# A change to a kernel

A Trainium2 kernel in raw Bass. Each change is traced through the code before it is run; then its result is given, and at the end why.

## The inputs

From the reference program:

~~~python
kernel_name = 'mk_adaln_ffn_d1_seqx_r4_7113fd'
_drawn_inputs = setup_inputs
def setup_inputs(seed: int=0):
    np.random.seed(seed)
    _w = jnp.asarray
    def _rec_inputs():
        import jax
        import jax.numpy as jnp
        _rk = jax.random.key(seed)
        x = -0.000125 + 0.9999 * jax.random.normal(jax.random.fold_in(_rk, 1), (128, 64, 256), jnp.float32)
        _lenS = 64 - jax.random.randint(jax.random.fold_in(_rk, 7), (128,), 0, max(1, 64 // 4) + 1, jnp.int32)
        _lenS2 = 64 - jax.random.randint(jax.random.fold_in(_rk, 8), (128,), 0, max(1, 64 // 4) + 1, jnp.int32)
        cond_1024 = -0.00493535 + 1.00056 * jax.random.normal(jax.random.fold_in(_rk, 11), (128, 256), jnp.float32)
        return (x, cond_1024)
    x, cond_1024 = _rec_inputs()
    def _L0_cond_setup():
        import jax, jax.numpy as jnp
        import numpy as np
        import math
        N, T, D, H = (64, 128, 256, 256)
        key = jax.random.key(seed)
        k1, k2, k3, k4 = jax.random.split(key, 4)
        x = jax.random.normal(k1, (N, T, D), dtype=jnp.float32)
        h0 = jax.random.normal(k2, (N, H), dtype=jnp.float32)
        Wx = jax.random.normal(k3, (D, H), dtype=jnp.float32) / math.sqrt(D)
        Wh = jax.random.normal(k4, (H, H), dtype=jnp.float32) / math.sqrt(H)
        b = jnp.zeros((H,), dtype=jnp.float32)
        return {'x': x, 'h0': h0, 'Wx': Wx, 'Wh': Wh, 'b': b}
    _L0_cond_all = _L0_cond_setup()
    _L0_cond_in = {k: v for k, v in _L0_cond_all.items() if k in ('Wx', 'Wh', 'b')}
    del _L0_cond_all
    def _L0_ffn_setup():
        import jax, jax.numpy as jnp
        import numpy as np
        B, S, D, E = (2, 512, 256, 8)
        key = jax.random.key(seed)
        ks = jax.random.split(key, 5)
        x = jax.random.normal(ks[0], (B, S, D), dtype=jnp.float32)
        router_w = jax.random.normal(ks[1], (E, D), dtype=jnp.float32) * 0.02
        router_b = jnp.zeros((E,), dtype=jnp.float32)
        expert_w = jax.random.normal(ks[2], (E, D, D), dtype=jnp.float32) * 0.02
        expert_b = jnp.zeros((E, D), dtype=jnp.float32)
        return {'x': x, 'router_w': router_w, 'router_b': router_b, 'expert_w': expert_w, 'expert_b': expert_b}
    _L0_ffn_all = _L0_ffn_setup()
    _L0_ffn_in = {k: v for k, v in _L0_ffn_all.items() if k in ('router_w', 'router_b', 'expert_w', 'expert_b')}
    del _L0_ffn_all
    return {'x': x, 'cond_1024': cond_1024, 'L0_cond_Wx': _L0_cond_in['Wx'], 'L0_cond_Wh': _L0_cond_in['Wh'], 'L0_cond_b': _L0_cond_in['b'], 'L0_ffn_router_w': _L0_ffn_in['router_w'], 'L0_ffn_router_b': _L0_ffn_in['router_b'], 'L0_ffn_expert_w': _L0_ffn_in['expert_w'], 'L0_ffn_expert_b': _L0_ffn_in['expert_b']}
def setup_inputs(seed=0):
    import zlib
    import numpy as np
    out = dict(_drawn_inputs(seed))
    spreads = {'L0_cond_b': (0.0, 0.426),
     'L0_ffn_router_b': (0.0, 0.286),
     'L0_ffn_expert_b': (0.0, 0.457)}
    factors = {'cond_1024': 7.126}
    for name, (base, spread) in spreads.items():
        noise = np.random.default_rng([zlib.crc32(name.encode()), seed]).standard_normal(out[name].shape)
        drawn = base * np.exp(spread * noise) if base else spread * noise
        out[name] = jnp.asarray(drawn.astype(out[name].dtype))
    for name, factor in factors.items():
        out[name] = (out[name] * factor).astype(out[name].dtype)
    return out
~~~

## The kernel

This version passes the check below. Parts that the changes do not touch are left out, as marked.

~~~python
from contextlib import ExitStack
import concourse.bass as bass
from concourse import mybir
F32 = mybir.dt.float32
F32R = mybir.dt.float32r
BF16 = mybir.dt.bfloat16
U32 = mybir.dt.uint32
ALU = mybir.AluOpType
ACT = mybir.ActivationFunctionType
AX = mybir.AxisListType
P = 128
T = 64
D = 256
KC = D // P
E = 8
NTOK = P * T
GS = 4
NG = T // GS
GW = GS * P
NB = 4
NI = NG // NB
CAP = NTOK + P
ROWS = E * CAP
LW = P + E
COL_L, COL_H1, COL_X = P, LW, LW + P
# ... lines 26 to 32 stand in the diff
    return not (isinstance(i, int) and i == 0)
def adaln_moe_kernel(nc, xT, x, cT, Wx, Wh, b, rwT, rb, weT, be, out):
    ctx = ExitStack()
    with ctx:
        def sb(name, shape, dt=F32):
            return ctx.enter_context(nc.sbuf_tensor(name, shape, dt))
        def ps(name, shape, dt=F32):
            return ctx.enter_context(nc.psum_tensor(name, shape, dt))
        def sem(name):
            return ctx.enter_context(nc.semaphore(name))
        srt = nc.dram_tensor("sorted_rows", [ROWS, RW], F32).ap()
        out_rows = out.rearrange("n t d -> (n t) d")
        wx = sb("wx", [P, KC, D])
        wx_hi = sb("wx_hi", [P, KC, D], F32R)
        wx_lo = sb("wx_lo", [P, KC, D], F32R)
        wh = sb("wh", [P, KC, D])
        bias = sb("bias", [P, KC])
        idr = sb("idr", [P, 2 * LW])
        rb_bc = sb("rb_bc", [P, GS, E])
        we = sb("we", [P, KC, E * D])
        we_hi = [sb(f"we_hi{k}", [P, E * D], F32R) for k in range(KC)]
        we_lo = [sb(f"we_lo{k}", [P, E * D], F32R) for k in range(KC)]
        be2 = sb("be2", [2, E * D])
        be_hi = sb("be_hi", [2, E * D], F32R)
        be_t = sb("be_t", [2, E * D])
        be_parts = sb("be_parts", [2, E * D], F32R)
        ones2 = sb("ones2", [2, P], F32R)
        tri = sb("tri", [P, P], BF16)
        ones = sb("ones", [P, P], BF16)
# ... lines 62 to 67 stand in the diff
        x_first = sb("x_first", [P, KC, GW])
        xg = [sb(f"xg{i}", [P, KC, GW]) for i in range(2)]
        x_hi = [sb(f"x_hi{i}", [P, KC, GW], F32R) for i in range(2)]
        x_lo = [sb(f"x_lo{i}", [P, KC, GW], F32R) for i in range(2)]
        h0 = sb("h0", [P, KC, P])
        hT = [sb(f"hT{i}", [P, KC, P]) for i in range(GS)]
        rows = [sb(f"rows{i}", [P, GS, RW]) for i in range(NB)]
        lg = sb("lg", [P, GS, E])
        mx = sb("mx", [P, GS])
        dl = sb("dl", [P, GS, E])
        ex = sb("ex", [P, GS, E])
        sm = sb("sm", [P, GS])
        sf = sb("sf", [P, GS])
        ea = sb("ea", [P, GS, E])
        ei = sb("ei", [P, GS])
        oh = sb("oh", [P, GS, E], BF16)
        oh_sum = sb("oh_sum", [P, E])
        cum = sb("cum", [P, E], BF16)
        region = sb("region", [P, GS])
        rs = sb("rs", [P, GS, E])
        slot = [sb(f"slot{i}", [P, GS], U32) for i in range(NB)]
        filler = sb("filler", [P, RW])
        frac = sb("frac", [P, E])
        scan = [sb(f"scan{i}", [P, E // 2 + E]) for i in range(4)]
        cex = sb("cex", [P, E])
# ... lines 93 to 98 stand in the diff
        tile_cols = sb("tile_cols", [P, 2])
        tab = sb("tab", [2, NT], U32)
        tile_in = [sb(f"tile_in{i}", [P, RW]) for i in range(RB)]
        tile_id = [sb(f"tile_id{i}", [P, 1], U32) for i in range(RB)]
        tile_out = [sb(f"tile_out{i}", [P, D]) for i in range(RB)]
        hs_hi = [sb(f"hs_hi{i}", [P, KC, P], F32R) for i in range(RP)]
        hs_lo = [sb(f"hs_lo{i}", [P, KC, P], F32R) for i in range(RP)]
        pre = [[ps(f"pre{i}{j}", [P, GW]) for j in range(KC)] for i in range(2)]
        ptr = [ps(f"ptr{i}", [P, 512]) for i in range(2)]
# ... lines 108 to 117 stand in the diff
        wx_in = sem("wx_in")
        wh_in = sem("wh_in")
        b_in = sem("b_in")
        r_in = sem("r_in")
        be_in = sem("be_in")
        x_first_in = sem("x_first_in")
        x_rest_in = sem("x_rest_in")
        we_in = sem("we_in")
        xg_in = [sem(f"xg_in{i}") for i in range(2)]
        xn_in = [sem(f"xn_in{i}") for i in range(NB)]
        consts = sem("consts")
        warm_ready = sem("warm_ready")
        g_chain = sem("g_chain")
        pool_go = sem("pool_go")
        v_chain = sem("v_chain")
        w_ready = sem("w_ready")
        split_ready = sem("split_ready")
        wx_done = sem("wx_done")
        pre_ready = sem("pre_ready")
        h_ready = sem("h_ready")
        tr_ready = sem("tr_ready")
        hn_ready = sem("hn_ready")
        d_ready = sem("d_ready")
        e_ready = sem("e_ready")
        oh_ready = sem("oh_ready")
        rank_ready = sem("rank_ready")
        slots_ready = sem("slots_ready")
        scat = [sem(f"scat{i}") for i in range(NB)]
# ... lines 146 to 151 stand in the diff
        h_chain = sem("h_chain")
        tabc_ready = sem("tabc_ready")
        tabp_ready = sem("tabp_ready")
        tab_ready = sem("tab_ready")
        t_in = [sem(f"t_in{i}") for i in range(RB)]
        t_tr = [sem(f"t_tr{i}") for i in range(RP)]
        t_hi = [sem(f"t_hi{i}") for i in range(RP)]
        t_lo = [sem(f"t_lo{i}") for i in range(RP)]
        t_y = [sem(f"t_y{i}") for i in range(RP)]
        t_o = [sem(f"t_o{i}") for i in range(RB)]
        t_out = [sem(f"t_out{i}") for i in range(RB)]
        def routed(i, bs, half):
            g = NB * i + bs
            return (g, 0, GS) if half is None else (g + half, half * GS // 2, GS // 2)
        block = ctx.enter_context(nc.Block())
        def column(eng, n, i, most):
            return nc.values_load_multi_w_load_instructions(
                tab[n:n + 1, bass.ds(i * RB, RB)], engines=[eng.engine], min_val=0, max_val=most,
                skip_runtime_bounds_check_because="the table holds nothing else")[1]
        @block.sync
        def _(sp):
            def load_group(i, bs):
                if later(i) or bs > 2:
                    sp.wait_ge(split_ready, NB * i + bs - 2)
                sp.dma_start(xg[bs % 2][:, :, :].rearrange("p k n -> p (k n)"),
                             xT[NB * i + bs, :, :]).then_inc(xg_in[bs % 2], 16)
            def load_rows(i, bs):
                if later(i):
                    sp.wait_ge(scat[bs], i * (16 * GS))
                sp.dma_start(rows[bs][:, :, COL_X:COL_X + D],
                             x[:, bass.ds((NB * i + bs) * GS, GS), :]).then_inc(xn_in[bs], 16)
            first = xT[0, :, :].rearrange("p (k n) -> p k n", k=KC)
            sp.dma_start(x_first[:, :, 0:P], first[:, :, 0:P]).then_inc(x_first_in, 16)
            sp.dma_start(h0[:, :, :].rearrange("p k n -> p (k n)"), cT).then_inc(wh_in, 16)
            sp.dma_start(x_first[:, :, P:GW], first[:, :, P:GW]).then_inc(x_rest_in, 16)
            load_group(0, 1)
            load_rows(0, 0)
            def body(i):
                for bs in range(0 if later(i) else 2, NB):
                    load_group(i, bs)
                    load_rows(*((i, bs - 1) if bs else (i - 1, NB - 1)))
                    if not later(i):
                        sp.wait_ge(consts, 1)
                        for e in range((bs - 2) * E // 2, (bs - 1) * E // 2):
                            sp.dma_start(srt[e * CAP:e * CAP + P, :], filler[:, :]).then_inc(filled, 16)
            body(0)
            with sp.Fori(1, NI) as i:
                body(i)
            load_rows(NI - 1, NB - 1)
# ... lines 201 to 207 stand in the diff
                    if later(i):
# ... lines 209 to 214 stand in the diff
        def _(pool):
            pool.memset(warm[:, 0:1], 0.0).then_inc(warm_ready, 1)
            pool.memset(idr[:, 0:P], 0.0).then_inc(g_chain, 1)
            pool.memset(idr[:, 2 * LW - P:2 * LW], 0.0).then_inc(g_chain, 1)
            pool.memset(tri[:, :], 1.0).then_inc(g_chain, 1)
            pool.memset(filler[:, :], 0.0).then_inc(g_chain, 1)
            pool.memset(ones[:, :], 1.0)
            pool.memset(ones2[:, :].bitcast(F32), 1.0)
            pool.memset(cum[:, :], 1.0)
            for bs in range(NB):
                pool.memset(rows[bs][:, :, COL_ID + 1:RW], 0.0)
            pool.iota(e_m8[:, :, :], pattern=[[0, GS], [1, E]], base=-E, channel_multiplier=0,
                      allow_small_or_imprecise_dtypes=True)
            pool.iota(pid[:, :], pattern=[[0, 1]], base=0, channel_multiplier=1,
                      allow_small_or_imprecise_dtypes=True)
# ... lines 230 to 235 stand in the diff
            pool.iota(ids[:, :], pattern=[[1, T]], base=0, channel_multiplier=T)
            pool.wait_ge(g_chain, 4)
            pool.iota(filler[:, COL_ID:COL_ID + 1].bitcast(U32), pattern=[[0, 1]], base=NTOK, channel_multiplier=0)
            for at in (0, 2 * LW - P):
                pool.affine_select(out=idr[:, at:at + P], in_=idr[:, at:at + P], compare_op=ALU.not_equal, fill=1.0,
                                   base=0, pattern=[[-1, P]], channel_multiplier=1)
            pool.affine_select(out=tri[:, :], in_=tri[:, :], compare_op=ALU.is_gt, fill=0.0,
                               base=0, pattern=[[1, P]], channel_multiplier=-1).then_inc(consts, 1)
            def scatter(i, bs, half=None):
                r, s0, n = routed(i, bs, half)
                pool.wait_ge(slots_ready, r + 1)
                pool.wait_ge(hn_ready, (NB * i + bs) * GS + s0 + n)
                pool.wait_ge(xn_in[bs], i * 16 + 16)
                pool.sem_inc(pool_go, 1)
                for s in range(s0, s0 + n):
                    pool.indirect_dma_start(
                        out=srt[:, :], out_offset=bass.IndirectOffsetOnAxis(ap=slot[bs][:, s:s + 1], axis=0),
                        in_=rows[bs][:, s, :], in_offset=None).then_inc(scat[bs], 16)
            with pool.Fori(0, NI - 1) as i:
                for bs in range(NB):
                    scatter(i, bs)
            for bs in range(NB - 1):
                scatter(NI - 1, bs)
            for half in range(2):
                scatter(NI - 1, NB - 1, half)
            last_token = pool.to_reg(NTOK - 1)
            with pool.Fori(0, NT // RB) as i:
                for q in range(RB):
                    pool.wait_ge(t_o[q], i + 1)
                    pool.sem_inc(pool_go, 1)
                    pool.indirect_dma_start(
                        out=out_rows, out_offset=bass.IndirectOffsetOnAxis(ap=tile_id[q][:, 0:1], axis=0),
                        in_=tile_out[q][:, :], in_offset=None,
                        bounds_check=last_token, oob_is_err=False).then_inc(t_out[q], 16)
            for q in range(RB):
                pool.wait_ge(t_out[q], 16 * (NT // RB))
        @block.scalar
        def _(act):
# ... lines 274 to 278 left out
            act.dma_start(idr[:, P:P + KC * E], rwT).then_inc(r_in, 16)
            act.dma_start(rb_bc[:, :, :], bass.AP(tensor=rb.tensor, offset=rb.offset,
                                                  ap=[[0, P], [0, GS], [1, E]])).then_inc(r_in, 16)
            act.dma_start(be2[:, :], bass.AP(tensor=be.tensor, offset=be.offset,
                                             ap=[[0, 2], [1, E * D]])).then_inc(be_in, 16)
# ... lines 284 to 291 left out
            def store_h(i, bs, s):
                t = NB * GS * i + GS * bs + s
                if s == 0 and later(i):
                    act.wait_ge(scat[bs], i * (16 * GS))
                act.wait_ge(tr_ready, t + 1)
                nc.scalar.copy(rows[bs][:, s, 0:COL_X], ptr[s % 2][:, 0:COL_X]).then_inc(hn_ready, 1)
            def exps(i, bs, half=None):
                r, s0, n = routed(i, bs, half)
                act.wait_ge(d_ready, r + 1)
                nc.scalar.activation(ex[:, s0:s0 + n, :], dl[:, s0:s0 + n, :], ACT.Exp).then_inc(e_ready, 1)
            def body(i):
                for bs in range(NB):
                    last = (i, bs - 1) if bs else (i - 1, NB - 1)
                    for s in range(GS):
# ... lines 306 to 308 left out
                        elif bs or later(i):
                            store_h(*last, GS - 1)
                        if s == 1 and (bs or later(i)):
                            exps(*last)
            body(0)
            with act.Fori(1, NI) as i:
                body(i)
            exps(NI - 1, NB - 1, 0)
            store_h(NI - 1, NB - 1, GS - 1)
            exps(NI - 1, NB - 1, 1)
            def tiles(i):
                for q in range(RB):
                    qp, n = q % RP, RB // RP * i + q // RP
                    act.wait_ge(t_tr[qp], n + 1)
                    if q >= RP or later(i):
                        act.wait_ge(t_y[qp], n)
                    nc.scalar.copy(hs_hi[qp][:, :, :].rearrange("p k n -> p (k n)"), pt2[qp][:, 0:D]).then_inc(t_hi[qp], 1)
            tiles(0)
            with act.Fori(1, NT // RB) as i:
                tiles(i)
# ... lines 329 to 331 left out
        def _(dve):
            V = nc.vector
            dve.wait_ge(wx_in, 16)
            V.tensor_copy(wx_hi[:, :, :], wx[:, :, :]).then_inc(w_ready, 1)
            dve.wait_ge(w_ready, 1)
            V.tensor_tensor(wx_lo[:, :, :], wx[:, :, :], wx_hi[:, :, :].bitcast(F32), ALU.subtract).then_inc(w_ready, 1)
            def split(i, bs):
# ... lines 339 to 341 left out
                if later(i) or bs > 2:
# ... lines 343 to 345 left out
                V.tensor_tensor(x_lo[ring][:, :, :], xg[ring][:, :, :], x_hi[ring][:, :, :].bitcast(F32),
                                ALU.subtract).then_inc(split_ready, 1)
            def route_choose(i, bs, half=None):
                r, s0, n = routed(i, bs, half)
                c = RK * r
                at = slice(s0, s0 + n)
                def over_e(a):
                    return a[:, at].rearrange("p (s o) -> p s o", o=1).to_broadcast([P, n, E])
                dve.wait_ge(hn_ready, (NB * i + bs) * GS + s0 + n)
                V.tensor_tensor(lg[:, at, :], rows[bs][:, at, COL_L:COL_L + E], rb_bc[:, at, :], ALU.add).then_inc(v_chain, 1)
                dve.wait_ge(v_chain, c + 1)
                V.reduce_max(mx[:, at], lg[:, at, :], AX.X).then_inc(v_chain, 1)
                dve.wait_ge(v_chain, c + 2)
                V.tensor_tensor(dl[:, at, :], lg[:, at, :], over_e(mx), ALU.subtract).then_inc(d_ready, 1)
                dve.wait_ge(d_ready, r + 1)
                V.scalar_tensor_tensor(out=ea[:, at, :], in0=dl[:, at, :], scalar=0.0, in1=e_m8[:, at, :],
                                       op0=ALU.is_ge, op1=ALU.mult).then_inc(v_chain, 1)
                dve.wait_ge(v_chain, c + 3)
                V.tensor_reduce(ei[:, at], ea[:, at, :], AX.X, ALU.min).then_inc(v_chain, 1)
                dve.wait_ge(v_chain, c + 4)
                V.tensor_tensor(oh[:, at, :], e_m8[:, at, :], over_e(ei), ALU.is_equal).then_inc(oh_ready, 1)
                if half != 1:
                    dve.wait_ge(oh_ready, r + 1)
                    V.tensor_reduce(oh_sum[:, :], oh[:, at, :].rearrange("p s e -> p e s"), AX.X,
                                    ALU.add).then_inc(sum_ready, 1)
            def route_place(i, bs, half=None):
                r, s0, n = routed(i, bs, half)
                c = RK * r + CHOOSE
                at = slice(s0, s0 + n)
                V.tensor_scalar(region[:, at], ei[:, at], float(CAP), float(E * CAP), ALU.mult, ALU.add)
                dve.wait_ge(rank_ready, r + 1)
                V.tensor_tensor(rs[:, at, :], p_rank[:, at, :], oh[:, at, :], ALU.mult).then_inc(v_chain, 1)
                if half != 1:
                    dve.wait_ge(sum_ready, r + 1)
                    if later(i) or bs:
                        dve.wait_ge(cum_ready, r)
                    V.tensor_tensor(cum[:, :], cum[:, :], oh_sum[:, :], ALU.add).then_inc(cum_ready, 1)
                dve.wait_ge(v_chain, c + 1)
                V.reduce_sum(sf[:, at], rs[:, at, :], AX.X)
                dve.wait_ge(e_ready, r + 1)
                V.reduce_sum(sm[:, at], ex[:, at, :], AX.X).then_inc(v_chain, 1)
                dve.wait_ge(v_chain, c + 2)
                if later(i) and not half:
                    dve.wait_ge(scat[bs], i * (16 * GS))
                V.tensor_tensor(slot[bs][:, at], region[:, at], sf[:, at], ALU.add)
                V.reciprocal(rows[bs][:, at, COL_W], sm[:, at])
                V.tensor_copy(rows[bs][:, at, COL_ID].bitcast(U32),
# ... lines 393 to 402 stand in the diff
                        split(i + 1, bs + 2 - NB)
                    if not later(i):
                        split_bias() if bs == 0 else split_experts(bs - 1)
                    elif last and bs == 0:
                        split_experts(NB - 1)
            def split_bias():
                dve.wait_ge(be_in, 16)
                V.tensor_copy(be_hi[:, :], be2[:, :])
                V.tensor_scalar(be_t[:, :], be2[:, :], pid[0:2, 0:1], None, ALU.mult).then_inc(w_ready, 1)
                dve.wait_ge(w_ready, 3)
                V.scalar_tensor_tensor(out=be_parts[:, :], in0=be_hi[:, :].bitcast(F32), scalar=sgn[:, 0:1],
                                       in1=be_t[:, :], op0=ALU.mult, op1=ALU.add).then_inc(w_ready, 1)
            def split_experts(n):
                k, at = divmod(n * (KC * E * D // NB), E * D)
                cols = slice(at, at + KC * E * D // NB)
                if n == 0:
                    dve.wait_ge(we_in, 16)
                V.tensor_copy(we_hi[k][:, cols], we[:, k, cols]).then_inc(we_ready, 1)
# ... lines 421 to 426 stand in the diff
            body(0)
            with dve.Fori(1, NI - 1) as i:
                body(i)
            body(NI - 1, last=True)
# ... lines 431 to 462 stand in the diff
                    dve.wait_ge(t_y[qp], n)
                dve.wait_ge(t_hi[qp], n + 1)
# ... lines 465 to 487 stand in the diff
            def project_first(s):
                cols = slice(s * P, (s + 1) * P)
                for j in range(KC):
                    for k in range(KC):
                        mm(acc(0, 0, s, j), wx[:, k, j * P:(j + 1) * P], x_first[:, k, cols],
                           start=(k == 0), stop=False, skip_group_check=True)
            def project(ring, s):
                j, k = s // KC, s % KC
                cols = slice(j * P, (j + 1) * P)
                mm(pre[ring][j][:, :], wx_hi[:, k, cols], x_hi[ring][:, k, :], start=(k == 0), stop=False, skip_group_check=True)
                mm(pre[ring][j][:, :], wx_lo[:, k, cols], x_hi[ring][:, k, :], start=False, stop=False, skip_group_check=True)
                last = mm(pre[ring][j][:, :], wx_hi[:, k, cols], x_lo[ring][:, k, :], start=False, stop=False, skip_group_check=True)
                if s == GS - 1:
                    last.then_inc(wx_done, 1)
            def recur(i, bs, s, first=False):
                t = NB * GS * i + GS * bs + s
                old = h0 if first else hT[(s - 1) % GS]
                for j in range(KC):
                    for k in range(KC):
                        if j == 0 and not first:
                            pe.wait_ge(h_ready, KC * t - 1 + k)
                        last = mm(acc(i, bs, s, j), wh[:, k, j * P:(j + 1) * P], old[:, k, :],
                                  start=False, stop=(k == KC - 1), skip_group_check=True)
                    last.then_inc(pre_ready, 1)
            def after(i, bs, s):
                t = NB * GS * i + GS * bs + s
                if later(i) or bs or s > 1:
                    pe.wait_ge(hn_ready, t - 1)
                for k in range(KC):
# ... lines 517 to 526 stand in the diff
                       oh[:, s, :].rearrange("p (o e) -> p o e", o=1).to_broadcast([P, end - 1 - s, E]),
                       start=False, stop=False, skip_group_check=True)
                if later(i) or bs:
                    pe.wait_ge(cum_ready, r)
                mm(p_rank[:, s0:end, :], ones[:, :], cum[:, :].rearrange("p (o e) -> p o e", o=1).to_broadcast([P, n, E]),
                   start=False, stop=True, skip_group_check=True).then_inc(rank_ready, 1)
            def body(i, last=False):
                for bs in range(NB):
                    before = (i, bs - 1) if bs else (i - 1, NB - 1)
                    started = bs > 0 or later(i)
                    for s in range(GS):
                        recur(i, bs, s, first=not started and s == 0)
                        late = last and bs == NB - 1
                        if late and s == 2:
                            rank(*before)
                        if not started and s + 1 < GS:
                            if s == 0:
                                pe.wait_ge(x_rest_in, 16)
                            project_first(s + 1)
                        if s:
                            if not started and s == 1:
                                pe.wait_ge(consts, 1)
                                pe.wait_ge(r_in, 32)
                            after(i, bs, s - 1)
                        elif started:
                            after(*before, GS - 1)
                        if not (last and bs == NB - 1):
                            if s == 0:
# ... lines 555 to 561 stand in the diff
            pe.wait_ge(wh_in, 32)
            body(0)
            with pe.Fori(1, NI - 1) as i:
                body(i)
            body(NI - 1, last=True)
# ... lines 567 to 582 stand in the diff
                if q >= RP or later(i):
                    pe.wait_ge(t_lo[qp], n)
                for k in range(KC):
                    last = nc.tensor.transpose(pt2[qp][:, k * P:(k + 1) * P], tile_in[q][:, k * LW:k * LW + P], idr[:, 0:P])
                last.then_inc(t_tr[qp], 1)
            def product(i, q, at):
                qp, n = q % RP, RB // RP * i + q // RP
                cols = bass.ds(at, D)
                if q >= RP:
                    pe.wait_ge(t_o[q - RP], i + 1)
                elif later(i):
                    pe.wait_ge(t_o[q + RP], i)
                mm(py[qp][:, 0:D], ones2[:, :], be_parts[:, cols], start=True, stop=False, skip_group_check=True)
                pe.wait_ge(t_hi[qp], n + 1)
                for k in range(KC):
                    mm(py[qp][:, 0:D], hs_hi[qp][:, k, :], we_hi[k][:, cols], start=False, stop=False, skip_group_check=True)
                    mm(py[qp][:, 0:D], hs_hi[qp][:, k, :], we_lo[k][:, cols], start=False, stop=False, skip_group_check=True)
                pe.wait_ge(t_lo[qp], n + 1)
                for k in range(KC):
# ... lines 602 to 617 stand in the diff
    import concourse.bacc as bacc
    from concourse.bass_utils import run_bass_kernel_spmd
    def chunks(a):
        a = np.asarray(a)
        return np.ascontiguousarray(a.reshape(KC, P, -1).transpose(1, 0, 2).reshape(P, -1))
    x = np.ascontiguousarray(x)
    xT = np.ascontiguousarray(x.reshape(P, NG, GS, KC, P).transpose(1, 4, 3, 2, 0).reshape(NG, P, KC * GW))
    arrays = {
        "xT": xT,
        "x": x,
        "cT": chunks(np.asarray(cond_1024).T),
        "Wx": chunks(L0_cond_Wx),
        "Wh": chunks(L0_cond_Wh),
        "b": chunks(np.asarray(L0_cond_b).reshape(D, 1)),
        "rwT": chunks(np.asarray(L0_ffn_router_w).T),
        "rb": np.ascontiguousarray(L0_ffn_router_b).reshape(1, E),
        "weT": chunks(np.asarray(L0_ffn_expert_w).transpose(2, 0, 1).reshape(D, E * D)),
        "be": np.ascontiguousarray(L0_ffn_expert_b).reshape(1, E * D),
    }
    nc = bacc.Bacc("TRN2", target_bir_lowering=False, num_devices=1)
    args = [nc.dram_tensor(n, a.shape, mybir.dt.from_np(a.dtype), kind="ExternalInput").ap() for n, a in arrays.items()]
    out = nc.dram_tensor("out", (P, T, D), F32, kind="ExternalOutput").ap()
# ... lines 640 to 642 left out
~~~

## The check

Each version is built for the chip and then run in the instruction-level simulator with its race detector on. The run must end, and the outputs must be finite and agree with the reference within bounds. A version can fail by a data race, a semaphore race, a deadlock, NaN or inf, wrong values, a read of memory that it has not written, or a refusal by the build. The simulator fills memory that was never written with NaN and refuses most reads of bytes that still belong to an earlier tile.

## Change 1, to the kernel above

~~~diff
--- before.py
+++ after.py
@@ -26,7 +26,7 @@
 COL_W, COL_ID = COL_X + D, COL_X + D + 1
 RW = 2 * D + 16
 NT = NTOK // P + E
-ROUND = 8388608.0
+ROUND = 1.5 * 2.0 ** 23
 RB = 8
 RP = 4
 def later(i):
@@ -62,6 +62,8 @@
         e_m8 = sb("e_m8", [P, GS, E])
         pid = sb("pid", [P, 1])
         tile_back = sb("tile_back", [P, E])
+        tile_on = sb("tile_on", [P, E])
+        first_row = sb("first_row", [P, E])
         warm = sb("warm", [P, 2])
         sgn = sb("sgn", [2, 1])
         ids = sb("ids", [P, T], U32)
@@ -93,6 +95,15 @@
         inl = sb("inl", [P, E])
         inr = sb("inr", [P, E])
         back = sb("back", [P, E])
+        done = sb("done", [P, E])
+        done_half = sb("done_half", [P, E])
+        cin8 = sb("cin8", [P, E])
+        todo_row = sb("todo_row", [P, E])
+        gap = sb("gap", [P, E])
+        prod2 = sb("prod2", [P, E])
+        over = sb("over", [P, 1])
+        over_at = sb("over_at", [NT, NT], BF16)
+        skip = sb("skip", [P, NT - RB], U32)
         at_row = sb("at_row", [P, E])
         prod = sb("prod", [P, E])
         inl_sum = sb("inl_sum", [P, 1])
@@ -108,10 +119,12 @@
         pcn = ps("pcn", [P, 512])
         prk = ps("prk", [P, 512])
         p_rank = prk[:, 0:GS * E].rearrange("p (s e) -> p s e", s=GS)
-        p_cnt = pcn[:, 64:64 + E]
-        p_tab = pcn[0:2, 128:128 + NT]
-        py = [pre[0][0], pre[0][1], pre[1][0], pre[1][1]]
-        pt2 = [ptr[0], ptr[1], pcn, prk]
+        p_early = prk[:, 64:64 + E]
+        p_cnt = prk[:, 72:72 + E]
+        p_tab = prk[0:2, 128:128 + NT]
+        p_over = prk[:, 256:256 + NT - RB]
+        pt2 = [pre[1][0], pre[1][1], ptr[0], ptr[1]]
+        py = [pre[0][0], pre[0][1], pcn, prk]
         def acc(i, bs, s, j):
             bank = (pcn, prk)[j] if bs == 0 and s % 2 and not later(i) else pre[bs % 2][j]
             return bank[:, s * P:(s + 1) * P]
@@ -146,6 +159,9 @@
         sum_ready = sem("sum_ready")
         cum_ready = sem("cum_ready")
         cnt_ready = sem("cnt_ready")
+        over_ready = sem("over_ready")
+        overp_ready = sem("overp_ready")
+        skip_ready = sem("skip_ready")
         filled = sem("filled")
         we_ready = sem("we_ready")
         hi_ready = sem("hi_ready")
@@ -201,7 +217,7 @@
             sp.wait_ge(filled, 16 * E)
             sp.wait_ge(tab_ready, 1)
             for bs in range(NB):
-                sp.wait_ge(scat[bs], NI * 16 * GS)
+                sp.wait_ge(scat[bs], (NI - 1) * 16 * GS)
             def tiles(i):
                 starts = column(sp, 0, i, ROWS - P)
                 for q in range(RB):
@@ -209,6 +225,9 @@
                         sp.wait_ge(t_o[q], i)
                     sp.dma_start(tile_in[q][:, :], srt[bass.ds(starts[q], P), :]).then_inc(t_in[q], 16)
             tiles(0)
+            sp.wait_ge(tab_ready, 2)
+            for bs in range(NB):
+                sp.wait_ge(scat[bs], NI * 16 * GS)
             with sp.Fori(1, NT // RB) as i:
                 tiles(i)
         @block.gpsimd
@@ -230,6 +249,10 @@
             pool.iota(sgn[:, :], pattern=[[0, 1]], base=1, channel_multiplier=-2,
                       allow_small_or_imprecise_dtypes=True)
             pool.iota(tile_back[:, :], pattern=[[CAP, E]], base=-P, channel_multiplier=-P,
+                      allow_small_or_imprecise_dtypes=True)
+            pool.iota(first_row[:, :], pattern=[[CAP, E]], base=P, channel_multiplier=0,
+                      allow_small_or_imprecise_dtypes=True)
+            pool.iota(tile_on[:, :], pattern=[[CAP, E]], base=P, channel_multiplier=P,
                       allow_small_or_imprecise_dtypes=True)
             for a in scan:
                 pool.memset(a[:, 0:E // 2], 0.0)
@@ -393,10 +416,15 @@
                               ids[:, bass.ds((NB * i + bs) * GS + s0, n)]).then_inc(slots_ready, 1)
             def body(i, last=False):
                 for bs in range(NB):
+                    if last and bs == 2:
+                        dve.wait_ge(tabp_ready, 1)
+                        V.tensor_copy(tab[:, 0:RB], p_tab[:, 0:RB]).then_inc(tab_ready, 1)
                     if bs or later(i):
                         before = (i, bs - 1) if bs else (i - 1, NB - 1)
                         route_choose(*before)
                         route_place(*before)
+                    if last and bs == 1:
+                        early_table()
                     if bs < NB - 2:
                         split(i, bs + 2)
                     elif not last:
@@ -421,6 +449,57 @@
                 dve.wait_ge(we_ready, 2 * n + 1)
                 V.tensor_tensor(we_lo[k][:, cols], we[:, k, cols], we_hi[k][:, cols].bitcast(F32),
                                 ALU.subtract).then_inc(we_ready, 1)
+            chain = [0]
+            def link(ins):
+                chain[0] += 1
+                ins.then_inc(h_chain, 1)
+                dve.wait_ge(h_chain, chain[0])
+            H = E // 2
+            whole = [a[:, H:H + E] for a in scan]
+            cin = whole[3]
+            def owners():
+                link(V.tensor_scalar(whole[0], frac[:, :], ROUND, ROUND, ALU.add, ALU.subtract))
+                for n in range(3):
+                    link(V.tensor_tensor(whole[n + 1], whole[n], scan[n][:, H - (1 << n):H - (1 << n) + E], ALU.add))
+                V.tensor_scalar(inl[:, :], cin, pid[:, 0:1], None, ALU.is_le)
+                link(V.tensor_tensor(cex[:, :], cin, whole[0], ALU.subtract))
+                V.scalar_tensor_tensor(out=inr[:, :], in0=cex[:, :], scalar=pid[:, 0:1], in1=inl[:, :],
+                                       op0=ALU.is_le, op1=ALU.subtract)
+                V.reduce_sum(inl_sum[:, :], inl[:, :], AX.X)
+            def columns():
+                V.tensor_scalar(tile_cols[:, 1:2], inl_sum[:, :], float(E - 1), float(D), ALU.min, ALU.mult)
+                link(V.tensor_tensor(prod[:, :], at_row[:, :], inr[:, :], ALU.mult))
+                V.reduce_sum(tile_cols[:, 0:1], prod[:, :], AX.X).then_inc(tabc_ready, 1)
+            def early_table():
+                dve.wait_ge(cnt_ready, 1)
+                link(V.tensor_scalar(frac[:, :], p_early, 1.0 / P, (3 * P - 1) / (2.0 * P), ALU.mult, ALU.subtract))
+                owners()
+                link(V.scalar_tensor_tensor(out=at_row[:, :], in0=cex[:, :], scalar=float(-P), in1=tile_on[:, :],
+                                            op0=ALU.mult, op1=ALU.add))
+                columns()
+                link(V.tensor_scalar(cin8[:, :], cin, float(RB), None, ALU.min))
+                link(V.scalar_tensor_tensor(out=done[:, :], in0=cex[:, :], scalar=float(RB), in1=cin8[:, :],
+                                            op0=ALU.min, op1=ALU.subtract))
+                link(V.tensor_scalar(done_half[:, :], done[:, :], -1.0, (P + 1) / (2.0 * P), ALU.mult, ALU.add))
+                link(V.scalar_tensor_tensor(out=todo_row[:, :], in0=done[:, :], scalar=float(-P), in1=first_row[:, :],
+                                            op0=ALU.mult, op1=ALU.add))
+            def late_table():
+                dve.wait_ge(cnt_ready, 2)
+                V.tensor_tensor(back[:, :], p_cnt, tile_back[:, :], ALU.add)
+                link(V.scalar_tensor_tensor(out=frac[:, :], in0=p_cnt, scalar=1.0 / P, in1=done_half[:, :],
+                                            op0=ALU.mult, op1=ALU.subtract))
+                owners()
+                link(V.scalar_tensor_tensor(out=at_row[:, :], in0=cex[:, :], scalar=float(P), in1=back[:, :],
+                                            op0=ALU.mult, op1=ALU.add))
+                columns()
+                link(V.tensor_tensor(gap[:, :], todo_row[:, :], at_row[:, :], ALU.subtract))
+                link(V.tensor_tensor(prod2[:, :], gap[:, :], inr[:, :], ALU.mult))
+                link(V.reduce_sum(over[:, :], prod2[:, :], AX.X))
+                V.tensor_scalar(over_at[:, :], idr[0:NT, 0:NT], over[0:NT, 0:1], None, ALU.mult).then_inc(over_ready, 1)
+                dve.wait_ge(tabp_ready, 2)
+                V.tensor_copy(tab[:, RB:NT], p_tab[:, RB:NT]).then_inc(tab_ready, 1)
+                dve.wait_ge(overp_ready, 1)
+                V.tensor_scalar(skip[:, :], p_over, pid[:, 0:1], float(NTOK), ALU.is_gt, ALU.mult).then_inc(skip_ready, 1)
             split(0, 1)
             dve.wait_ge(consts, 1)
             dve.wait_ge(r_in, 32)
@@ -431,32 +510,6 @@
             for half in range(2):
                 route_choose(NI - 1, NB - 1, half)
                 route_place(NI - 1, NB - 1, half)
-            chain = [0]
-            def link(ins):
-                chain[0] += 1
-                ins.then_inc(h_chain, 1)
-                dve.wait_ge(h_chain, chain[0])
-            H = E // 2
-            whole = [a[:, H:H + E] for a in scan]
-            dve.wait_ge(cnt_ready, 1)
-            V.tensor_tensor(back[:, :], p_cnt, tile_back[:, :], ALU.add)
-            link(V.tensor_scalar(frac[:, :], p_cnt, 1.0 / P, (P + 1) / (2.0 * P), ALU.mult, ALU.subtract))
-            link(V.tensor_scalar(whole[0], frac[:, :], ROUND, ROUND, ALU.add, ALU.subtract))
-            for n in range(3):
-                link(V.tensor_tensor(whole[n + 1], whole[n], scan[n][:, H - (1 << n):H - (1 << n) + E], ALU.add))
-            cin = whole[3]
-            V.tensor_scalar(inl[:, :], cin, pid[:, 0:1], None, ALU.is_le)
-            link(V.tensor_tensor(cex[:, :], cin, whole[0], ALU.subtract))
-            V.scalar_tensor_tensor(out=inr[:, :], in0=cex[:, :], scalar=pid[:, 0:1], in1=inl[:, :],
-                                   op0=ALU.is_le, op1=ALU.subtract)
-            V.reduce_sum(inl_sum[:, :], inl[:, :], AX.X)
-            link(V.scalar_tensor_tensor(out=at_row[:, :], in0=cex[:, :], scalar=float(P), in1=back[:, :],
-                                        op0=ALU.mult, op1=ALU.add))
-            V.tensor_scalar(tile_cols[:, 1:2], inl_sum[:, :], float(E - 1), float(D), ALU.min, ALU.mult)
-            link(V.tensor_tensor(prod[:, :], at_row[:, :], inr[:, :], ALU.mult))
-            V.reduce_sum(tile_cols[:, 0:1], prod[:, :], AX.X).then_inc(tabc_ready, 1)
-            dve.wait_ge(tabp_ready, 1)
-            V.tensor_copy(tab[:, :], p_tab).then_inc(tab_ready, 1)
             def low_parts(i, q):
                 qp, n = q % RP, RB // RP * i + q // RP
                 if q >= RP or later(i):
@@ -465,23 +518,34 @@
                 V.tensor_tensor(hs_lo[qp][:, :, :].rearrange("p k n -> p (k n)"), pt2[qp][:, 0:D],
                                 hs_hi[qp][:, :, :].rearrange("p k n -> p (k n)").bitcast(F32),
                                 ALU.subtract).then_inc(t_lo[qp], 1)
-            def tiles(i):
+            def finish(i, q):
+                qp, n = q % RP, RB // RP * i + q // RP
+                if later(i):
+                    dve.wait_ge(t_out[q], i * 16)
+                dve.wait_ge(t_y[qp], n + 1)
+                ids_in = tile_in[q][:, COL_ID:COL_ID + 1].bitcast(U32)
+                if later(i):
+                    V.tensor_tensor(tile_id[q][:, :], ids_in, skip[:, bass.ds((i - 1) * RB + q, 1)], ALU.max)
+                else:
+                    V.tensor_copy(tile_id[q][:, :], ids_in)
+                V.scalar_tensor_tensor(out=tile_out[q][:, :], in0=py[qp][:, 0:D],
+                                       scalar=tile_in[q][:, COL_W:COL_W + 1],
+                                       in1=tile_in[q][:, COL_X:COL_X + D],
+                                       op0=ALU.mult, op1=ALU.add).then_inc(t_o[q], 1)
+            low_ahead = RP
+            for q in range(low_ahead):
+                low_parts(0, q)
+            late_table()
+            for q in range(RB):
+                finish(0, q)
+                if q + low_ahead < RB:
+                    low_parts(0, q + low_ahead)
+            with dve.Fori(1, NT // RB) as i:
                 low_parts(i, 0)
                 for q in range(RB):
                     if q + 1 < RB:
                         low_parts(i, q + 1)
-                    qp, n = q % RP, RB // RP * i + q // RP
-                    if later(i):
-                        dve.wait_ge(t_out[q], i * 16)
-                    dve.wait_ge(t_y[qp], n + 1)
-                    V.tensor_copy(tile_id[q][:, :], tile_in[q][:, COL_ID:COL_ID + 1].bitcast(U32))
-                    V.scalar_tensor_tensor(out=tile_out[q][:, :], in0=py[qp][:, 0:D],
-                                           scalar=tile_in[q][:, COL_W:COL_W + 1],
-                                           in1=tile_in[q][:, COL_X:COL_X + D],
-                                           op0=ALU.mult, op1=ALU.add).then_inc(t_o[q], 1)
-            tiles(0)
-            with dve.Fori(1, NT // RB) as i:
-                tiles(i)
+                    finish(i, q)
         @block.tensor
         def _(pe):
             mm = nc.tensor.matmul
@@ -517,10 +581,18 @@
                     last = mm(ptr[s % 2][:, k * P:k * P + LW], hT[s][:, k, :], idr[:, k * LW:(k + 1) * LW],
                               start=(k == 0), stop=(k == KC - 1), skip_group_check=True)
                 last.then_inc(tr_ready, 1)
-            def rank(i, bs, half=None):
+            def rank(i, bs, half=None, counts=None):
                 r, s0, n = routed(i, bs, half)
                 end = s0 + n
                 pe.wait_ge(oh_ready, r + 1)
+                if counts == "early":
+                    pe.wait_ge(cum_ready, r)
+                    mm(p_early, ones[:, :], cum[:, :], start=True, stop=True, skip_group_check=True).then_inc(cnt_ready, 1)
+                elif counts == "all":
+                    for s in range(s0, end):
+                        mm(p_cnt, ones[:, :], oh[:, s, :], start=(s == s0), stop=False, skip_group_check=True)
+                    pe.wait_ge(cum_ready, r)
+                    mm(p_cnt, ones[:, :], cum[:, :], start=False, stop=True, skip_group_check=True).then_inc(cnt_ready, 1)
                 mm(p_rank[:, s0:end, :], tri[:, :], oh[:, s0:end, :], start=True, stop=False, skip_group_check=True)
                 for s in range(s0, end - 1):
                     mm(p_rank[:, s + 1:end, :], ones[:, :],
@@ -555,7 +627,11 @@
                                 pe.wait_ge(split_ready, NB * i + bs + 1)
                             project(1 - bs % 2, s)
                         if s == 1 and started and not late:
-                            rank(*before)
+                            rank(*before, counts="early" if last and bs == 1 else None)
+                        if last and bs == 2 and s == 0:
+                            pe.wait_ge(tabc_ready, 1)
+                            mm(p_tab[:, 0:RB], tile_cols[:, :], idr[:, 0:RB], start=True, stop=True,
+                               skip_group_check=True).then_inc(tabp_ready, 1)
             pe.wait_ge(wx_in, 16)
             pe.wait_ge(x_first_in, 16)
             project_first(0)
@@ -567,16 +643,6 @@
             pe.wait_ge(h_ready, KC * T)
             after(NI - 1, NB - 1, GS - 1)
             rank(NI - 1, NB - 1, 0)
-            rank(NI - 1, NB - 1, 1)
-            for s in range(GS // 2, GS):
-                mm(p_cnt, ones[:, :], oh[:, s, :], start=(s == GS // 2), stop=False, skip_group_check=True)
-            mm(p_cnt, ones[:, :], cum[:, :], start=False, stop=True, skip_group_check=True).then_inc(cnt_ready, 1)
-            pe.wait_ge(tabc_ready, 1)
-            mm(p_tab, tile_cols[:, :], idr[:, 0:NT], start=True, stop=True, skip_group_check=True).then_inc(tabp_ready, 1)
-            pe.wait_ge(w_ready, 4)
-            pe.wait_ge(we_ready, 2 * NB)
-            pe.wait_ge(tab_ready, 1)
-            pe.wait_ge(hn_ready, T)
             def turn(i, q):
                 qp, n = q % RP, RB // RP * i + q // RP
                 pe.wait_ge(t_in[q], i * 16 + 16)
@@ -602,16 +668,39 @@
                     last = mm(py[qp][:, 0:D], hs_lo[qp][:, k, :], we_hi[k][:, cols], start=False, stop=(k == KC - 1),
                               skip_group_check=True)
                 last.then_inc(t_y[qp], 1)
-            def tiles(i):
+            pe.wait_ge(tab_ready, 1)
+            matrix_at = column(pe, 1, 0, (E - 1) * D)
+            turn(0, 0)
+            turn(0, 1)
+            rank(NI - 1, NB - 1, 1, counts="all")
+            pe.wait_ge(hn_ready, T)
+            turn(0, 2)
+            turn(0, 3)
+            pe.wait_ge(w_ready, 4)
+            pe.wait_ge(we_ready, 2 * NB)
+            for q in range(RP - 1):
+                product(0, q, matrix_at[q])
+            pe.wait_ge(tabc_ready, 2)
+            mm(p_tab[:, RB:NT], tile_cols[:, :], idr[:, 0:NT - RB], start=True, stop=True,
+               skip_group_check=True).then_inc(tabp_ready, 1)
+            pe.wait_ge(over_ready, 1)
+            mm(p_over, ones[0:NT, :], over_at[:, 0:NT - RB], start=True, stop=True,
+               skip_group_check=True).then_inc(overp_ready, 1)
+            pe.wait_ge(skip_ready, 1)
+            product(0, RP - 1, matrix_at[RP - 1])
+            turn(0, RP)
+            for q in range(RP, RB):
+                if q + 1 < RB:
+                    turn(0, q + 1)
+                product(0, q, matrix_at[q])
+            pe.wait_ge(tab_ready, 2)
+            with pe.Fori(1, NT // RB) as i:
                 matrix_at = column(pe, 1, i, (E - 1) * D)
                 turn(i, 0)
                 for q in range(RB):
                     if q + 1 < RB:
                         turn(i, q + 1)
                     product(i, q, matrix_at[q])
-            tiles(0)
-            with pe.Fori(1, NT // RB) as i:
-                tiles(i)
 def kernel(x, cond_1024, L0_cond_Wx, L0_cond_Wh, L0_cond_b, L0_ffn_router_w, L0_ffn_router_b, L0_ffn_expert_w,
            L0_ffn_expert_b):
     import numpy as np
~~~

### Trace

1. The diff, in order.
- `ROUND` becomes 1.5·2^23.
- New SBUF names: `tile_on`, `first_row`, `done`, `done_half`, `cin8`, `todo_row`, `gap`, `prod2`, `over`, `over_at` (bf16), `skip` (U32).
- `p_early`, `p_cnt`, `p_tab`, `p_over` all move into bank `prk`. `pt2` becomes pre[1][0..1], ptr0, ptr1. `py` becomes pre[0][0..1], pcn, prk.
- New semaphores: `over_ready`, `overp_ready`, `skip_ready`.
- SP: the first round waits `scat` 192, later rounds wait `tab_ready` 2 and `scat` 256.
- Pool: two iotas.
- DVE: `early_table` at last body bs 1, tab copy at bs 2, `late_table` after four `low_parts`, `finish` with `skip`.
- PE: counts inside `rank`, an early `p_tab` matmul, an unrolled first round.

2. Early counts. `cum` starts at 1 on 128 partitions, so `p_early` is cnt+128. `frac` is cnt/128 − 127/256. cnt 0 gives −0.496, 127 gives 0.496, 128 gives 0.504; rounding yields 0, 0, 1, a floor. The negative value needs a constant whose neighbours below are also spaced by 1; 1.5·2^23 has them. Good.

3. Which tokens does the early table cover? At last bs 1, `rank(3,0)` has r = 12 and `pe.wait_ge(cum_ready, r)`, so groups 0..11. SP waits `scat[bs]` at 3·64 = 192, the scatters of i = 0..2. Can an i = 3 increment stand in for one of those? DVE waits `scat[bs]` ≥ 192 before writing slots of i = 3, and pool waits `slots_ready`. It cannot. 6144 tokens give at least 41 full tiles, so 8 are available.

4. Late table. `done_half` = n + 129/256, and `frac` = cnt/128 + 127/256 − n, a ceiling less the done tiles n. At most 71 tiles in all, less 8, fits 64 columns. Late `at_row` = e·CAP + cnt − 128·j, backwards from the end. `todo_row` − `at_row` is the overlap with finished rows or filler, positive at most 127, exact in bf16; negative ones round but stay negative. `skip` is 8192 where it exceeds `pid`, which the pool's bounds check drops. Unused tiles have row 0, all filler. `skip` index (i−1)·8+q runs 0..63; `tab` columns run 8..71. Values hold.

5. Early use of `prk`. DVE reads `p_early` after `route_place(3,0)` waited `rank_ready` 13, so the rank matmuls that follow `p_early` are complete. The early `p_tab` matmul waits `tabc_ready` 1, after that read. DVE's copy `tab[:, 0:RB]` precedes `route_choose(3,1)`, whose `oh_ready` 14 gates the next `prk` write. Closed. `cum` is not updated before `rank_ready` 13, so the count reads the right sum.

6. Deadlock around bs 2? DVE waits `tabp_ready` 1 after it has done `split(3,3)`, value 15, which PE's project at bs 2 needs. PE's s 0 recurrence and `after` need ACT's work on group 13, not `route_choose(3,1)`; ACT's exps comes at s 1. No cycle. In the first round `low_parts(0,0..3)` need `t_tr` from turns 0..3, all issued before any product; `late_table` needs `cnt_ready` 2 from the rank call between turns. This closes too.

7. New bank owners. turn(0,0) and turn(0,1) write pre[1], last read by ACT before `h_ready` KC·T. turn(0,2), turn(0,3) write ptr0 and ptr1 after `hn_ready` 64. Products 0 and 1 use pre[0], product 2 uses pcn, long idle. Product 3 uses prk after `skip_ready`. Each has its wait.

8. Late use of `prk`, side by side. DVE, after `columns()` raised `tabc_ready` to 2: gap, prod2, over, then `over_at` with `.then_inc(over_ready, 1)`, then `dve.wait_ge(tabp_ready, 2)` and `V.tensor_copy(tab[:, RB:NT], p_tab[:, RB:NT])`. PE: wait `tabc_ready` 2, `p_tab` matmul with `tabp_ready`, wait `over_ready` 1, `p_over` matmul. Is the copy ordered before the `p_over` write?

9. The only gate on `p_over` is `over_ready`, raised by the instruction before the copy. The copy raises `tab_ready` 2, which PE waits for only before its Fori. The copy's gate, `tabp_ready`, is raised by the matmul before `p_over`. So both the copy and `p_over` may start once `over_at` and the `p_tab` matmul are done, and nothing orders the two.

10. Do they touch the same bank? `p_tab` is `prk[0:2, 128:200]`, copied at columns 136..199; `p_over` is `prk[:, 256:320]` on 128 partitions. Bytes are disjoint, but both lie in one 2 KiB bank, and partitions 0..1 are in quadrant 0, which `p_over` writes too. The Trainium skill's PSUM page states that a TensorE write with a VectorE read on one bank × quadrant collides even at disjoint columns, and asks for a guard by bank.

11. Could timing always separate them? The `p_tab` matmul is issued at `tabc_ready`, four DVE instructions before `over_ready`. It would normally be done first, so both sides are released by the completion of `over_at` itself: DVE goes directly into the copy, PE directly into `p_over`. That places them together rather than apart. `ACC` placement in the kernel (`(pcn, prk)[j] if bs == 0 and s % 2`) shows the same hazard being avoided by bank elsewhere.

12. The remaining reads. `skip` is computed after `overp_ready` 1, and product(0,3) waits `skip_ready`. `tile_cols` is rewritten only after DVE waited `tabp_ready` 1. `over` and `inl_sum` are followed by a `link` before use. `late_table` reads `p_cnt` before `tabc_ready` 2. All hold.

13. Weighing: arithmetic, indices and wait cycles hold. The fault met is the unordered pair on bank `prk`: the late `tab` copy on VectorE against the `p_over` matmul. It exists in every run, before any output could be compared. The forecast is a data race of the PSUM bank kind; the doubt is whether disjoint columns count for the detector.

Verdict before the run: it fails with a data race (chance of passing: 17 in 100).

### Result

The version failed with a data race.

~~~text
PsumBankConflict: PSUM bank conflict (core 0): PE WRITE(prk) and the earlier DVE READ(prk) both use PSUM bank 7, partitions 0-31, and nothing orders them: the earlier instruction is DVE instruction #337 and engine PE is only synchronized with DVE instructions through #336.
Prior Instruction I-1649 : DVE TensorCopy wait:S[tabp_ready]>=2 out=[dt.uint32@tab_set+8:[[72, 2], [1, 64]]] in=[dt.float32@prk_set+136:[[512, 2], [1, 64]]]  update:S[tab_ready]++1
Current Instruction I-2725 :  PE Matmult wait:S[over_ready]>=1 out=[dt.float32@prk_set+256:[[512, 128], [1, 64]]] in=[dt.bfloat16@over_at_set:[[72, 72], [1, 64]], dt.bfloat16@ones_set:[[128, 72], [1, 128]]] start_tensor_calc=True stop_tensor_calc=True tile_size=(128, 128) tile_position=(0, 0)  update:S[overp_ready]++1
~~~

## Trying a fix

Steps 8 to 10 found this fault: DVE instruction #337 is the `tab[:, RB:NT]` copy, reading `prk` from column 136, while PE's `p_over` write at column 256 knows DVE only through #336, the `over_at` instruction. PE has to wait for the copy's own increment, `tab_ready` 2, before that write.

~~~diff
--- before.py
+++ after.py
@@ -685,4 +685,5 @@
                skip_group_check=True).then_inc(tabp_ready, 1)
             pe.wait_ge(over_ready, 1)
+            pe.wait_ge(tab_ready, 2)
             mm(p_over, ones[0:NT, :], over_at[:, 0:NT - RB], start=True, stop=True,
                skip_group_check=True).then_inc(overp_ready, 1)
~~~

The copy raises `tab_ready` to 2 on completion, so the `p_over` write now follows its read of bank 7. The copy needs only `tabp_ready` 2, raised by the matmul PE has already issued, so no wait cycle forms, and no count changes. The other `prk` writes printed have their gates. What remains is a fault beyond the stopping point, in the skipped rows or the later rounds; none shows in the lines. Chance of passing: 88 in 100.

The patched version passed the check.

The run confirms that the one added wait orders the copy before the `p_over` write, with no wait cycle and no further fault in the simulator; the patched version was not run on a chip. The patch cures the fault. It gives up the overlap of the copy with the `p_over` matmul, which was the fault itself; the later `tab_ready` 2 wait before the Fori is redundant. No other place needs mending.

## Why change 1 failed

The deciding rule comes from the Trainium skill's PSUM page: a TensorE write and a VectorE read must be kept apart by bank × quadrant, not by address. Before the change `p_tab` lay in `pcn`, one copy read the whole table, no `p_over` existed, and PE waited `tab_ready` 1 before its tile work. A chip would be exposed whenever the two accesses overlap (chip not run).

The trace in hindsight. The forecast was right, and steps 8 to 10 decided it.

Recounted, these hold: `frac` is −127/256 at count 0; 6144 tokens give at least 41 full tiles; at most 71 tiles leave 63 for 64 columns; group 15's split gives `split_ready` 15.

Step 7's "last read by ACT before `h_ready` KC·T" rests on left-out scalar lines. Step 11's timing is an estimate, since PE reaches the `tabc_ready` 2 wait after it has issued products 0 to 2, and its remark on `acc` placement is a guess at intent. The result settles the doubt in step 13: the detector counts disjoint columns of one bank. The patched version passed with one wait more, which bears out the cause.

To carry over. When a change packs several small PSUM results into one bank, check each TensorE write there against every VectorE or ScalarE read or write of the same bank and quadrant, whatever its columns. One of the two accesses must be ordered after the other has completed; a wait on an instruction issued just before that other access does not order them.
